# A change to a kernel

A Trainium2 kernel in Tile for eight cores. Each change is traced through the code before it is run; then its result is given, and at the end why.

## The inputs

From the reference program:

~~~python
kernel_name = 'mk_macaron_d1_jaxref_r4_709d52'
~~~

The reference program's inputs, by name, type and shape, before any split over the cores:

~~~text
L0_attn_hidden_states: bfloat16 [1, 2048, 512]
L0_attn_Wq: bfloat16 [512, 768]
L0_attn_Wk: bfloat16 [512, 768]
L0_attn_Wv: bfloat16 [512, 768]
L0_attn_Wa: bfloat16 [512, 6]
L0_attn_Wb: bfloat16 [512, 6]
L0_attn_Wg: bfloat16 [512, 768]
L0_attn_Wo: bfloat16 [768, 512]
L0_attn_conv_q: bfloat16 [768, 4]
L0_attn_conv_k: bfloat16 [768, 4]
L0_attn_conv_v: bfloat16 [768, 4]
L0_attn_rms_w: bfloat16 [128]
L0_ffn_gate_w: bfloat16 [8, 512]
L0_ffn_gate_b: bfloat16 [8]
L0_ffn_bias: bfloat16 [8]
L0_ffn_w1: bfloat16 [8, 352, 512]
L0_ffn_b1: bfloat16 [8, 352]
L0_ffn_w2: bfloat16 [8, 512, 352]
L0_ffn_b2: bfloat16 [8, 512]
~~~

## The kernel

This version passes the check below.

~~~python
import math
from contextlib import ExitStack
import ml_dtypes
import numpy as np
import concourse.bass as bass
from concourse import mybir
from concourse.libnrt import PhysicalAddress
from concourse.replica_groups import get_dma_mask_from_physical, logical_to_physical_core_id
FP32 = mybir.dt.float32
BF16 = mybir.dt.bfloat16
U32 = mybir.dt.uint32
ACT = mybir.ActivationFunctionType
ALU = mybir.AluOpType
ENG = mybir.EngineType
NC = 8
T = 256
D = 512
E = 8
H = 352
EH = E * H
NJ = EH // 128
NB = NJ // 2
W1P = ((0, 2), (2, 4), (4, 7), (7, 11))
W2P = ((0, 6), (6, 11))
MAGIC = 12582912.0
EPS = 1e-5
MESH = ("core_a", "core_b", "hbm")
def input_shard_spec():
    return {
        "L0_attn_hidden_states": (None, MESH, None),
        "L0_ffn_w1": ("hbm", None, ("core_a", "core_b")),
        "L0_ffn_w2": ("hbm", ("core_a", "core_b"), None),
    }
def _consts():
    bf = ml_dtypes.bfloat16
    sel = np.zeros((72, 3, 2, 128), np.float32)
    for i in range(3):
        for h in range(2):
            cols = slice(64 * h, 64 * h + 64)
            sel[2 * i + h, i, 0, cols] = 1.0
            sel[32 + 2 * i + h, i, 0, cols] = 1.0
            sel[64 + 2 * i + h, i, 1, cols] = 1.0
    selE = np.zeros((8, 2, 128), np.float32)
    for e in range(E):
        selE[e, e // 4, 32 * (e % 4) : 32 * (e % 4) + 32] = 1.0
    cf = np.zeros((128, 144), np.float32)
    cf[:, 0:128] = np.eye(128)
    pp = np.arange(128) % 64
    inv = (1.0 / 10000.0 ** ((2.0 * pp).astype(np.float32) / np.float32(128))).astype(np.float32)
    cf[:, 128] = (inv.astype(np.float64) / (2 * math.pi)).astype(np.float32)
    cf[:, 129] = math.pi / 2
    cf[:, 130] = EPS
    cf[:, 132] = 1.0 / cf[:, 128]
    cf[:, 136:144] = np.arange(8)
    carry = np.zeros((NC, 128, 16), np.float32)
    halo = np.zeros((NC, 24, 3), np.float32)
    for r in range(NC):
        carry[r, :, 0:r] = 1.0
        carry[r, :, 8 + r : 16] = 1.0
        if r > 0:
            for i in range(3):
                halo[r, (r - 1) * 3 + i, i] = 1.0
    idb = np.zeros((128, 258), np.float32)
    idb[:, 0:128] = np.eye(128)
    idb[:, 128:256] = -np.eye(128)
    idb[0:64, 256] = 1.0
    idb[64:128, 257] = 1.0
    return idb.astype(bf), sel.astype(bf), selE.astype(bf), cf, carry, halo.astype(bf)
def kernel(tc, ins, outs):
    nc = tc.nc
    g = lambda n: ins["L0_" + n]
    x_d = g("attn_hidden_states")
    out = outs[0]
    id_np, sel_np, selE_np, cf_np, carry_np, halo_np = _consts()
    id_d = nc.inline_tensor(id_np, name="id_tab")
    sel_d = nc.inline_tensor(sel_np, name="sel_tab")
    selE_d = nc.inline_tensor(selE_np, name="selE_tab")
    cf_d = nc.inline_tensor(cf_np, name="cf_tab")
    carry_d = nc.inline_tensor(carry_np, name="carry_tab")
    halo_d = nc.inline_tensor(halo_np, name="halo_tab")
    with ExitStack() as es:
        cst = es.enter_context(tc.tile_pool(name="cst", bufs=1))
        wp = es.enter_context(tc.tile_pool(name="wp", bufs=1))
        act = es.enter_context(tc.tile_pool(name="act", bufs=1))
        wk = es.enter_context(tc.tile_pool(name="wk", bufs=2))
        ps = es.enter_context(tc.tile_pool(name="ps", bufs=4, space=bass.MemoryType.PSUM))
        pst = es.enter_context(tc.tile_pool(name="pst", bufs=2, space=bass.MemoryType.PSUM))
        psy = es.enter_context(tc.tile_pool(name="psy", bufs=1, space=bass.MemoryType.PSUM))
        wes = ExitStack()
        raww = wes.enter_context(tc.tile_pool(name="raww", bufs=1))
        w1T = [wp.tile([128, 8, b - a, 128], BF16, name=f"w1T{a}") for a, b in W1P]
        w2T = [wp.tile([128, 8, b - a, 128], BF16, name=f"w2T{a}") for a, b in W2P]
        hbuf = cst.tile([24, D], BF16, name="hbuf")
        cbuf = [cst.tile([128, 8, 3], FP32, name=f"cbuf{n}") for n in range(3)]
        every = act.tile([128, 7, 2, D], BF16, name="every")
        cce = ExitStack()
        cc = cce.enter_context(
            tc.collective(replica_groups=[list(range(8))], shared_outs=[t[:] for t in w1T + w2T] + [hbuf[:]] + [t[:] for t in cbuf], sems=10)
        )
        s_w1, s_w2, s_halo, s_carry = cc.sems[0:4], cc.sems[4:6], cc.sems[6], cc.sems[7:10]
        es.enter_context(tc.manual_schedule(engines={ENG.PE, ENG.Pool, ENG.DVE, ENG.Activation}))
        x0 = act.tile([128, 2, D], BF16, name="x0")
        xv = x_d[0].rearrange("(t p) d -> p t d", p=128)
        w1o = raww.tile([128, NB, 128], BF16, name="w1o")
        w1v = g("ffn_w1")[:, :, :].rearrange("e h d -> (e h) d").rearrange("(p j) d -> p j d", j=NB)
        idt = cst.tile([128, 258], BF16, name="idt")
        ident = idt[:, 0:128]
        nident = idt[:, 128:256]
        blk2 = idt[:, 256:258]
        w2o = raww.tile([128, 4, H], BF16, name="w2o")
        gw_n = cst.tile([8, D], BF16, name="gw_n")
        gb = cst.tile([128, 2, 8], BF16, name="gb")
        b1n = cst.tile([128, 2, NB], BF16, name="b1n")
        b2 = cst.tile([128, D], BF16, name="b2")
        cf = cst.tile([128, 144], FP32, name="cf")
        selE = cst.tile([128, 2, 128], BF16, name="selE")
        sel = cst.tile([128, 3, 2, 128], BF16, name="sel")
        cmz = cst.tile([128, 2, 128], BF16, name="cmz")
        wz = cst.tile([128, 512], BF16, name="wz")
        nc.vector.memset(wz[:], 1.0)
        nc.vector.memset(cmz[:], 0.0)
        nc.vector.memset(selE[:], 0.0)
        nc.sync.dma_start(out=idt[:, 0:128], in_=id_d[:, 0:128])
        nc.scalar.dma_start(out=w1o[:, 0:2], in_=w1v[:, 0:2])
        nc.sync.dma_start(out=x0[:, 0], in_=xv[:, 0])
        nc.scalar.dma_start(out=x0[:, 1], in_=xv[:, 1])
        nc.sync.dma_start(out=w1o[:, 2:11], in_=w1v[:, 2:11])
        nhalf = cst.tile([128, 1], FP32, name="nhalf")
        nc.gpsimd.memset(nhalf[:], -0.5)
        nc.gpsimd.memset(b2[:], 0.0)
        nc.gpsimd.memset(sel[:], 0.0)
        nc.sync.dma_start(out=gw_n[:], in_=g("ffn_gate_w")[:, :])
        nc.sync.dma_start(out=gb[:, 0], in_=g("ffn_gate_b")[:].rearrange("(o e) -> o e", o=1).to_broadcast([128, 8]))
        nc.sync.dma_start(out=gb[:, 1], in_=g("ffn_bias")[:].rearrange("(o e) -> o e", o=1).to_broadcast([128, 8]))
        nc.sync.dma_start(out=cf[:], in_=cf_d[:, :])
        nc.sync.dma_start(out=b1n[:], in_=g("ffn_b1")[:, :].flatten().rearrange("(h p j) -> p h j", h=2, j=NB))
        nc.sync.dma_start(out=selE[0:8], in_=selE_d[:, :, :])
        nc.sync.dma_start(out=b2[0:8], in_=g("ffn_b2")[:, :])
        wab = cst.tile([128, 2, 4, 6], BF16, name="wab")
        cw = cst.tile([128, 3, 3, 2, 4], BF16, name="cw")
        rw = cst.tile([128, 2], BF16, name="rw")
        hsel = cst.tile([24, 3], BF16, name="hsel")
        cmask = cst.tile([128, 16], FP32, name="cmask")
        for i, n in enumerate(("q", "k", "v")):
            nc.sync.dma_start(
                out=cw[:, i], in_=g("attn_conv_" + n)[:, :].rearrange("(i p e) k -> p i e k", i=3, p=128)
            )
        for i, n in enumerate(("Wa", "Wb")):
            nc.sync.dma_start(out=wab[:, i], in_=g("attn_" + n)[:, :].rearrange("(k p) c -> p k c", p=128))
        for b in range(2):
            nc.sync.dma_start(out=rw[64 * b : 64 * b + 64], in_=g("attn_rms_w")[:].rearrange("(p e) -> p e", e=2))
        nc.sync.dma_start(out=sel[0:72], in_=sel_d[:, :, :, :])
        nc.sync.dma_start(out=idt[:, 128:258], in_=id_d[:, 128:258])
        pid = nc.sync.partition_id()
        nc.sync.dma_start(out=hsel[:], in_=halo_d[bass.ds(pid, 1), :, :].rearrange("o p k -> p (o k)"))
        nc.sync.dma_start(out=cmask[:], in_=carry_d[bass.ds(pid, 1), :, :].rearrange("o p k -> p (o k)"))
        dum = cst.tile([8, 4], BF16, name="dum")
        nc.scalar.activation(dum[:, 0:1], wz[0:8, 0:1], ACT.Silu)
        class LN:
            def __init__(self, xin):
                self.xin = xin
            def bn(self):
                self.st = wk.tile([128, 6], FP32, tag="st", name="st")
                nc.vector.bn_stats(self.st[:], self.xin)
            def rest(self):
                self.mv = wk.tile([128, 2], FP32, tag="mv", name="mv")
                nc.vector.bn_aggr(self.mv[:], self.st[:])
                ve = wk.tile([128, 1], FP32, tag="ve", name="ve")
                nc.vector.tensor_scalar_add(ve[:], self.mv[:, 1:2], EPS)
                self.rs = wk.tile([128, 1], FP32, tag="rs", name="rs")
                nc.gpsimd.tensor_tensor(out=self.rs[:], in0=ve[:], in1=nhalf[:], op=ALU.pow)
            def rest_act(self):
                self.mv = wk.tile([128, 2], FP32, tag="mv", name="mv")
                nc.vector.bn_aggr(self.mv[:], self.st[:])
                sd = wk.tile([128, 1], FP32, tag="sd", name="sd")
                nc.scalar.activation(sd[:], self.mv[:, 1:2], ACT.Sqrt, bias=cf[:, 130:131])
                self.rs = wk.tile([128, 1], FP32, tag="rs", name="rs")
                nc.vector.reciprocal(self.rs[:], sd[:])
            def stats(self):
                self.bn()
                self.rest()
            def negate(self):
                self.nm = wk.tile([128, 1], FP32, tag="nm", name="nm")
                nc.vector.tensor_scalar(out=self.nm[:], in0=self.mv[:, 0:1], scalar1=-1.0, scalar2=None, op0=ALU.mult)
            def apply_act(self, xn):
                nb = wk.tile([128, 1], FP32, tag="nb", name="nb")
                nc.gpsimd.tensor_mul(nb[:], self.nm[:], self.rs[:])
                nc.scalar.activation(xn, self.xin, ACT.Identity, scale=self.rs[:, 0:1], bias=nb[:, 0:1])
            def apply(self, xn):
                nc.vector.tensor_scalar(
                    out=xn, in0=self.xin, scalar1=self.mv[:, 0:1], scalar2=self.rs[:, 0:1], op0=ALU.subtract, op1=ALU.mult
                )
        def split_hl(y, hi, lo):
            nc.scalar.copy(hi, y)
            nc.vector.tensor_sub(lo, y, hi)
        def transpose_tile(xn, dst, eng=nc.vector.tensor_copy):
            p = pst.tile([128, 1024], BF16, tag="pt", name="pt")
            for k in range(4):
                nc.tensor.transpose(p[:, k * 128 : (k + 1) * 128], xn[:, k * 128 : (k + 1) * 128], ident)
            eng(dst, p[:, 0:512].rearrange("p (k t) -> p k t", k=4))
        w1s = [raww.tile([128, b - a, 128], BF16, name=f"w1s{a}") for a, b in W1P]
        w2s = [raww.tile([128, b - a, 128], BF16, name=f"w2s{a}") for a, b in W2P]
        w2of = w2o[:].rearrange("p e h -> p (e h)")
        def share(src, own, pieces, n, eng, dst, sem):
            lo, hi = pieces[n]
            p = ps.tile([128, 1024], BF16, tag="ps", name="psh")
            for j in range(lo, hi):
                nc.tensor.transpose(p[:, (j - lo) * 128 : (j - lo + 1) * 128], src(j), ident)
            eng(own[n][:], p[:, 0 : 128 * (hi - lo)].rearrange("p (j d) -> p j d", d=128))
            inc = cc.remote_dma_broadcast_einops(dst[n][:], own[n][:], remote_sem=sem[n], repeat="R p j f -> S p R j f")
            cc.wait_inc(sem[n], inc, acquire=[dst[n][:]])
        def share_w1(n, eng):
            share(lambda j: w1o[:, j], w1s, W1P, n, eng, w1T, s_w1)
        def share_w2(n, eng):
            share(lambda j: w2of[:, j::NB], w2s, W2P, n, eng, w2T, s_w2)
        def w1block(n, k):
            j, half = n // 2, n % 2
            for t, (a, b) in zip(w1T, W1P):
                if a <= j < b:
                    return t[:, 2 * k + half, j - a]
        def w2block(n, q):
            j, half = n // 2, n % 2
            for t, (a, b) in zip(w2T, W2P):
                if a <= j < b:
                    return t[:].rearrange("p (q h) j d -> p q h j d", h=2)[:, q, half, j - a]
        gwT = cst.tile([128, 4, 8], BF16, name="gwT")
        b1T = cst.tile([128, 2, NB], FP32, name="b1T")
        def prep_small():
            p_ = pst.tile([128, 1024], BF16, tag="pt", name="pt")
            for k in range(4):
                nc.tensor.transpose(p_[:, k * 8 : k * 8 + 8], gw_n[:, k * 128 : (k + 1) * 128], ident[0:8, 0:8])
            nc.vector.tensor_copy(out=gwT[:].rearrange("p k e -> p (k e)"), in_=p_[:, 0:32])
        class Gate:
            def scores(self, xnT):
                sc = ps.tile([128, 2, 8], FP32, tag="ps", name="sc")
                for t in range(2):
                    for k in range(4):
                        nc.tensor.matmul(
                            sc[:, t], lhsT=xnT[:, k, t * 128 : (t + 1) * 128], rhs=gwT[:, k], start=(k == 0), stop=(k == 3)
                        )
                self.sc = sc
            def pick(self):
                s = wk.tile([128, 2, 8], FP32, tag="s", name="s")
                nc.vector.tensor_add(s[:], self.sc[:], gsum[:].unsqueeze(1).to_broadcast([128, 2, 8]))
                m8 = wk.tile([128, 2, 8], FP32, tag="m8", name="m8")
                i8 = wk.tile([128, 2, 8], U32, tag="i8", name="i8")
                for t in range(2):
                    nc.vector.max(m8[:, t], s[:, t])
                dd = wk.tile([128, 2, 1], FP32, tag="dd", name="dd")
                nc.vector.tensor_sub(dd[:], m8[:, :, 0:1], m8[:, :, 1:2])
                self.th = wk.tile([128, 2, 1], FP32, tag="th", name="th")
                nc.scalar.activation(self.th[:], dd[:], ACT.Tanh, scale=0.5)
                for t in range(2):
                    nc.vector.max_index(i8[:, t], m8[:, t], s[:, t])
                self.i8 = i8
            def onehot(self):
                idf = wk.tile([128, 2, 2], FP32, tag="idf", name="idf")
                nc.vector.tensor_copy(out=idf[:], in_=self.i8[:, :, 0:2])
                self.eq = wk.tile([128, 2, 2, 8], FP32, tag="eq", name="eq")
                nc.vector.tensor_tensor(
                    out=self.eq[:],
                    in0=cf[:, 136:144].unsqueeze(1).unsqueeze(1).to_broadcast([128, 2, 2, 8]),
                    in1=idf[:].unsqueeze(3).to_broadcast([128, 2, 2, 8]),
                    op=ALU.is_equal,
                )
                self.gg = wk.tile([128, 2, 2], FP32, tag="gg", name="gg")
                for u, v in ((0, 0.25), (1, -0.25)):
                    nc.vector.tensor_scalar(
                        out=self.gg[:, :, u : u + 1], in0=self.th[:], scalar1=v, scalar2=0.25, op0=ALU.mult, op1=ALU.add
                    )
            def weigh(self):
                em = wk.tile([128, 2, 2, 8], FP32, tag="em", name="em")
                nc.vector.tensor_mul(em[:], self.eq[:], self.gg[:].unsqueeze(3).to_broadcast([128, 2, 2, 8]))
                nc.vector.tensor_add(cmz[:, :, 0:8], em[:, :, 0], em[:, :, 1])
            def comb(self):
                self.combT = wk.tile([128, T], BF16, tag="combT", name="combT")
                p = ps.tile([128, 1024], BF16, tag="ps", name="pc")
                for t in range(2):
                    nc.tensor.transpose(p[:, t * 128 : (t + 1) * 128], cmz[:, t], ident)
                nc.vector.tensor_copy(out=self.combT[:], in_=p[:, 0:256])
                self.cbt = act.tile([128, 2, T], BF16, tag="cbt", name="cbt")
            def bcast(self):
                p = ps.tile([128, 2, T], FP32, tag="ps", name="pb")
                for u in range(2):
                    nc.tensor.matmul(p[:, u], lhsT=selE[:, u], rhs=self.combT[:], start=True, stop=True)
                nc.vector.tensor_copy(out=self.cbt[:], in_=p[:])
        def scale_h(h, cbt, j):
            nc.vector.tensor_mul(h[:, 2 * j : 2 * j + 2], h[:, 2 * j : 2 * j + 2], cbt[:])
        phs = {}
        def up_mm(j, xnT, s=slice(0, T)):
            if j not in phs:
                phs[j] = ps.tile([128, 2, T], FP32, tag="ps", name="ph")
            for u in range(2):
                for k in range(4):
                    nc.tensor.matmul(
                        phs[j][:, u, s], lhsT=w1block(2 * j + u, k), rhs=xnT[:, k, s], start=(k == 0), stop=(k == 3)
                    )
        def up_act(j, h):
            p = phs.pop(j)
            for u in range(2):
                nc.scalar.activation(h[:, 2 * j + u], p[:, u], ACT.Silu, bias=b1T[:, u, j : j + 1])
        def down(t, h, y, lo, hi):
            for n in range(lo, hi):
                nc.tensor.matmul(
                    y[:], lhsT=h[:, n, t * 128 : (t + 1) * 128], rhs=w2block(n, slice(0, 4)), start=False, stop=(n == NJ - 1)
                )
        def down_half(t, n, h, y, lo, hi):
            for j in range(lo, hi):
                nc.tensor.matmul(
                    y, lhsT=h[:, j, t * 128 : (t + 1) * 128], rhs=w2block(j, slice(2 * n, 2 * n + 2)), start=False, stop=(j == NJ - 1)
                )
        def bias(t, combT, y, first):
            nc.tensor.matmul(y[:], lhsT=combT[:, t * 128 : (t + 1) * 128], rhs=b2[:], start=first, stop=False)
        def warm(n):
            p = pst.tile([128, 512], FP32, tag="pt", name="pwarm")
            for _ in range(n):
                nc.tensor.matmul(p[:], lhsT=wz[:, 0:128], rhs=wz[:], start=True, stop=True)
        def warm_in(n):
            p = ps.tile([128, 512], FP32, tag="ps", name="pwarm")
            for _ in range(n):
                nc.tensor.matmul(p[:], lhsT=wz[:, 0:128], rhs=wz[:], start=True, stop=True)
        def send(oc, n, t, c):
            for arm in tc.SwitchCoreId([ENG.Pool], n=256):
                rank = arm.logical % 8
                peers = [logical_to_physical_core_id(arm.logical - rank + r, arm.node_id_4) for r in range(8)]
                masks = [get_dma_mask_from_physical(q, peers[0]) for q in peers]
                if rank == 0:
                    oc.wait_entry_barrier(synchronizes=[every[:, :, t, c]])
                    oc.wait_inc(oc.sems[n], sum(bin(m).count("1") for m in masks[1:]), acquire=[every[:, :, t, c]])
                    continue
                dst = PhysicalAddress.from_phys(peers[0], node_id=arm.node_id_4)
                oc.remote_dma(
                    every[:, rank - 1, t, c],
                    x3[:, t, c],
                    remote_sem=oc.sems[n],
                    pid=dst.pnc,
                    routing_id=dst.rid,
                    dma_engine_mask=masks[rank],
                )
        xnT = act.tile([128, 4, T], BF16, tag="xnT", name="xnT")
        xn = [wk.tile([128, D], BF16, tag="xn", name="xn") for t in range(2)]
        h = act.tile([128, NJ, T], BF16, tag="h", name="h")
        gt = Gate()
        done = 0
        ln = [LN(x0[:, t]) for t in range(2)]
        warm(4)
        share_w1(0, nc.scalar.copy)
        ya = [psy.tile([128, T], FP32, tag=f"y{n}", name=f"ya{n}") for n in range(2)]
        y1 = pst.tile([128, D], FP32, tag="pt", name="y1")
        cols = [slice(0, 256), slice(256, 512)]
        warm_in(1)
        for y, c in zip(ya, cols):
            nc.tensor.matmul(y[:], lhsT=ident, rhs=x0[:, 0, c], start=True, stop=False)
        warm_in(1)
        ln[0].stats()
        share_w1(1, nc.scalar.copy)
        nc.scalar.dma_start(out=w2o[:], in_=g("ffn_w2")[:, :, :].rearrange("e p h -> p e h"))
        ln[1].bn()
        ln[0].apply(xn[0][:])
        ln[1].rest()
        share_w1(2, nc.scalar.copy)
        share_w1(3, nc.scalar.copy)
        transpose_tile(xn[0], xnT[:, :, 0:128])
        nc.tensor.matmul(y1[:], lhsT=ident, rhs=x0[:, 1], start=True, stop=False)
        warm_in(1)
        ln[1].apply(xn[1][:])
        up_mm(0, xnT, slice(0, 128))
        transpose_tile(xn[1], xnT[:, :, 128:256])
        up_mm(1, xnT, slice(0, 128))
        prep_small()
        up_mm(0, xnT, slice(128, 256))
        up_mm(1, xnT, slice(128, 256))
        nc.vector.tensor_copy(out=b1T[:], in_=b1n[:])
        up_act(0, h)
        up_act(1, h)
        gsum = cst.tile([128, 8], FP32, name="gsum")
        nc.vector.tensor_add(gsum[:], gb[:, 0], gb[:, 1])
        def ldw(nm):
            t = wp.tile([128, 4, 768], BF16, name=nm)
            nc.gpsimd.dma_start(out=t[:], in_=g("attn_" + nm)[:, :].rearrange("(k p) c -> p k c", p=128))
            return t
        for j in range(2, NB):
            up_mm(j, xnT)
            up_act(j, h)
            if j == 2:
                gt.scores(xnT)
                gt.pick()
                gt.onehot()
                gt.weigh()
            if j == 3:
                share_w2(0, nc.scalar.copy)
            if j == 4:
                share_w2(1, nc.scalar.copy)
                wk_, wq, wv, wg = ldw("Wk"), ldw("Wq"), ldw("Wv"), ldw("Wg")
            if j == 4:
                gt.comb()
            if j == 5:
                gt.bcast()
            if j >= 6:
                for _ in range(2):
                    if done < j:
                        scale_h(h, gt.cbt, done)
                        done += 1
        while done < NB:
            scale_h(h, gt.cbt, done)
            done += 1
        cwf = cst.tile([128, 12, 4], FP32, name="cwf")
        cwv = cwf[:].rearrange("p (i c) k -> p i c k", c=4)
        nc.gpsimd.tensor_copy(out=cwv[:, :, 0], in_=cw[:, 1, :, 0])
        nc.gpsimd.tensor_scalar(out=cwv[:, :, 1], in0=cw[:, 0, :, 0], scalar1=-1.0, scalar2=None, op0=ALU.mult)
        nc.gpsimd.tensor_copy(out=cwv[:, :, 2:4], in_=cw[:, 2])
        diag = wp.tile([128, 12, 4, 128], BF16, name="diag")
        nc.gpsimd.affine_select(
            out=diag[:].rearrange("p c k m -> p (c k) m"),
            in_=cwf[:].rearrange("p c k -> p (c k)").unsqueeze(2).to_broadcast([128, 48, 128]),
            pattern=[[0, 48], [-1, 128]],
            compare_op=ALU.is_equal,
            fill=0.0,
            base=0,
            channel_multiplier=1,
        )
        wabx = cst.tile([128, 4, 128], BF16, name="wabx")
        nc.gpsimd.memset(wabx[:], 0.0)
        nc.gpsimd.tensor_copy(out=wabx[:, :, 0:6], in_=wab[:, 0])
        nc.gpsimd.tensor_copy(out=wabx[:, :, 32:38], in_=wab[:, 0])
        nc.gpsimd.tensor_copy(out=wabx[:, :, 64:70], in_=wab[:, 1])
        zer = cst.tile([128, T], BF16, name="zer")
        nc.gpsimd.memset(zer[:], 0.0)
        cmT = cst.tile([128, T], BF16, name="cmT")
        nc.gpsimd.memset(cmT[:], 0.0)
        ca = cst.tile([128, 6, 9], FP32, name="ca")
        cd = cst.tile([128, 6, 9], FP32, name="cd")
        nc.gpsimd.memset(ca[:], 0.0)
        nc.gpsimd.memset(cd[:], 0.0)
        rwf = cst.tile([128, 2], FP32, name="rwf")
        nc.gpsimd.tensor_copy(out=rwf[:], in_=rw[:])
        wes.close()
        att = es.enter_context(tc.tile_pool(name="att", bufs=1, reuse_waits="tile"))
        xT = att.tile([128, 4, T + 3], BF16, name="xT")
        xn2 = att.tile([128, 2, D], BF16, name="xn2")
        x1h = act.tile([128, 2, D], BF16, name="x1h")
        x1l = act.tile([128, 2, D], BF16, name="x1l")
        bias(1, gt.combT, y1, False)
        for y, c in zip(ya, cols):
            nc.tensor.matmul(y[:], lhsT=gt.combT[:, 0:128], rhs=b2[:, c], start=False, stop=False)
        down(1, h, y1, 0, NJ)
        ln = LN(y1[:])
        ln.stats()
        ln.negate()
        ln.apply_act(xn2[:, 1])
        inc = cc.remote_dma_broadcast_einops(
            hbuf[:], xn2[125:128, 1], remote_sem=s_halo, repeat="R p f -> S (R p) f"
        )
        cc.wait_inc(s_halo, inc, acquire=[hbuf[:]])
        wo = wp.tile([128, 3, 2, D], BF16, name="wo")
        nc.gpsimd.dma_start(out=wo[:], in_=g("attn_Wo")[:, :].rearrange("(i p e) n -> p i e n", i=3, p=128))
        for j in range(16):
            for n in range(2):
                down_half(0, n, h, ya[n][:], j, j + 1)
        transpose_tile(xn2[:, 1], xT[:, :, 3 + 128 : 3 + 256])
        split_hl(y1[:], x1h[:, 1], x1l[:, 1])
        sta = wk.tile([128, 2, 6], FP32, tag="sta", name="sta")
        for n in range(2):
            down_half(0, n, h, ya[n][:], 16, NJ)
            nc.vector.bn_stats(sta[:, n], ya[n][:])
        ln = LN(ya[1][:])
        ln.st = sta
        ln.rest()
        raw = att.tile([128, 12, T + 3], BF16, name="raw")
        srcs = [c for i in range(3) for c in ((wk_, 256 * i), (wq, 256 * i), (wv, 256 * i), (wv, 256 * i + 1))]
        def proj(grp, lo, hi):
            p = ps.tile([128, 512], FP32, tag="ps", name="pr")
            n = hi - lo
            pv = p[:, 0 : 3 * n].rearrange("p (c n) -> p c n", c=3)
            for u in range(3):
                w, off = srcs[3 * grp + u]
                end = 256 * (off // 256 + 1)
                for k in range(4):
                    nc.tensor.matmul(pv[:, u], lhsT=w[:, k, off:end:2], rhs=xT[:, k, lo:hi], start=(k == 0), stop=(k == 3))
            nc.scalar.activation(raw[:, 3 * grp : 3 * grp + 3, lo:hi], pv, ACT.Copy, scale=cf[:, 128:129])
        sg = att.tile([128, 3, 2, T], BF16, name="sg")
        def gate(i, t):
            s = slice(128 * t, 128 * t + 128)
            p = ps.tile([128, 2, 128], FP32, tag="ps", name="pg")
            for e in range(2):
                for k in range(4):
                    nc.tensor.matmul(
                        p[:, e],
                        lhsT=wg[:, k, 256 * i + e : 256 * (i + 1) : 2],
                        rhs=xT[:, k, 3 + 128 * t : 131 + 128 * t],
                        start=(k == 0),
                        stop=(k == 3),
                    )
            nc.scalar.activation(sg[:, i, :, s], p[:], ACT.Silu)
        def apply_halves(ln, ys, xn):
            nb = wk.tile([128, 1], FP32, tag="nb", name="nb")
            nc.vector.scalar_tensor_tensor(
                out=nb[:], in0=ln.mv[:, 0:1], scalar=-1.0, in1=ln.rs[:], op0=ALU.mult, op1=ALU.mult
            )
            nc.scalar.activation(xn[:, 0:256], ys[0][:], ACT.Identity, scale=ln.rs[:, 0:1], bias=nb[:, 0:1])
            ln.xin = ys[1][:]
            ln.apply(xn[:, 256:512])
        def transpose_halves(xn):
            ts = [
                pst.tile([128, 1024], BF16, tag="pt", name="pta"),
                ps.tile([128, 1024], BF16, tag="ps", name="ptb"),
            ]
            for n in range(2):
                for k in range(2):
                    at = 256 * n + 128 * k
                    nc.tensor.transpose(ts[n][:, 128 * k : 128 * k + 128], xn[:, at : at + 128], ident)
            return [t[:, 0:256].rearrange("p (k t) -> p k t", k=2) for t in ts]
        proj(0, 131, 259)
        apply_halves(ln, ya, xn2[:, 0])
        proj(1, 131, 259)
        proj(2, 131, 259)
        p = ps.tile([128, 4, 4], FP32, tag="ps", name="phl")
        for k in range(4):
            nc.tensor.matmul(p[:, k, 0:3], lhsT=hbuf[:, k * 128 : (k + 1) * 128], rhs=hsel[:], start=True, stop=True)
        nc.vector.tensor_copy(out=xT[:, :, 0:3], in_=p[:, :, 0:3])
        ta, tb = transpose_halves(xn2[:, 0])
        nc.scalar.copy(xT[:, 0:2, 3:131], ta)
        nc.vector.tensor_copy(out=xT[:, 2:4, 3:131], in_=tb)
        proj(3, 131, 259)
        for n, c in enumerate(cols):
            split_hl(ya[n][:], x1h[:, 0, c], x1l[:, 0, c])
        csb = att.tile([128, 3, 2, T], BF16, name="csb")
        pk = [att.tile([128, 3], FP32, name=f"pk{n}") for n in range(3)]
        rs_ = {}
        hh = act.tile([128, NJ * T], BF16, tag="h", name="hh")
        mm = hh[:, 0 : 12 * T].rearrange("p (m i e t) -> p m i e t", m=2, i=3, e=2)
        loc = att.tile([128, 3, 2, T], FP32, name="loc")
        vv = att.tile([128, 3, 2, T], BF16, name="vv")
        def conv(c, p, start, stop):
            for k in range(4):
                nc.tensor.matmul(
                    p, lhsT=diag[:, c, k], rhs=raw[:, c, k : k + T], start=start and k == 0, stop=stop and k == 3
                )
        def angle(i):
            p = ps.tile([128, 512], FP32, tag="ps", name="pd")
            conv(4 * i, p[:, 0:T], True, False)
            conv(4 * i + 1, p[:, 0:T], False, True)
            kk = wk.tile([128, T], FP32, tag="kk", bufs=3, name="kk")
            nc.scalar.activation(kk[:], p[:, 0:T], ACT.Copy, bias=MAGIC)
            return p, kk
        def reduce_angle(i, u):
            p, kk = u
            r = wk.tile([128, T], FP32, tag="r", bufs=3, name="r")
            nc.vector.scalar_tensor_tensor(
                out=r[:], in0=kk[:], scalar=MAGIC, in1=p[:, 0:T], op0=ALU.subtract, op1=ALU.subtract
            )
            rs_[i] = r
        def trig(i):
            r = rs_[i]
            ra = wk.tile([128, T], FP32, tag="ra", name="ra")
            nc.scalar.activation(ra[:], r[:], ACT.Abs)
            nc.scalar.activation(csb[:, i, 1], r[:], ACT.Sin, scale=-2 * math.pi)
            nc.scalar.activation(csb[:, i, 0], ra[:], ACT.Sin, scale=-2 * math.pi, bias=cf[:, 129:130])
        def vconv(i):
            p = ps.tile([128, 2, T], FP32, tag="ps", name="pv")
            for e in range(2):
                conv(4 * i + 2 + e, p[:, e], True, True)
            return p
        def mix(i):
            for m in range(2):
                nc.vector.tensor_mul(mm[:, m, i], vv[:, i], csb[:, i, m].unsqueeze(1).to_broadcast([128, 2, T]))
        def write(i):
            p = ps.tile([128, 2, T], FP32, tag="ps", name="pw")
            nc.tensor.matmul(p[:, 0], lhsT=ident, rhs=mm[:, 0, i, 0], start=True, stop=False)
            nc.tensor.matmul(p[:, 0], lhsT=nident, rhs=mm[:, 1, i, 1], start=False, stop=True)
            nc.tensor.matmul(p[:, 1], lhsT=ident, rhs=mm[:, 0, i, 1], start=True, stop=False)
            nc.tensor.matmul(p[:, 1], lhsT=ident, rhs=mm[:, 1, i, 0], start=False, stop=True)
            return p
        def scan(i, p, a, es_=(0, 1)):
            for e in es_:
                nc.vector.tensor_tensor_scan(loc[:, i, e], a[:, 0], p[:, e], initial=0.0, op0=ALU.mult, op1=ALU.add)
        def decay(i, tag):
            p = psy.tile([128, 2, T], FP32, tag=tag, name="pdc")
            nc.tensor.matmul(p[:, 0], lhsT=sel[:, i, 0], rhs=abT[:], start=True, stop=True)
            nc.tensor.matmul(p[:, 1], lhsT=sel[:, i, 1], rhs=abT[:], start=True, stop=True)
            be = wk.tile([128, T], BF16, tag="be", bufs=3, name="be")
            nc.scalar.activation(be[:], p[:, 1], ACT.Copy, scale=cf[:, 132:133])
            a = wk.tile([128, 1, T], FP32, tag="alS", bufs=3, name="alS")
            nc.scalar.copy(a[:, 0], p[:, 0])
            return a, be
        def strength(i, p, be):
            nc.vector.tensor_mul(vv[:, i], p[:], be[:].unsqueeze(1).to_broadcast([128, 2, T]))
        def scale_wo(i):
            for e in range(2):
                nc.gpsimd.tensor_scalar(
                    out=wo[:, i, e], in0=wo[:, i, e], scalar1=rwf[:, e : e + 1], scalar2=None, op0=ALU.mult
                )
        scale_wo(0)
        scale_wo(1)
        proj(0, 0, 131)
        pab = ps.tile([128, T], FP32, tag="ps", name="pab")
        for k in range(4):
            nc.tensor.matmul(pab[:], lhsT=wabx[:, k], rhs=xT[:, k, 3:], start=(k == 0), stop=(k == 3))
        th = att.tile([128, T], FP32, name="tha")
        nc.scalar.activation(th[:], pab[:], ACT.Tanh, scale=0.5)
        proj(1, 0, 131)
        al32 = att.tile([128, T], FP32, name="al32")
        nc.vector.tensor_scalar(out=al32[:], in0=th[:], scalar1=0.5, scalar2=0.5, op0=ALU.mult, op1=ALU.add)
        abT = att.tile([128, T], BF16, name="abT")
        nc.vector.tensor_copy(out=abT[:], in_=al32[:])
        nc.vector.tensor_sub(abT[32:64], al32[32:64], abT[32:64])
        u0 = angle(0)
        proj(2, 0, 131)
        d0, be0 = decay(0, "y1")
        reduce_angle(0, u0)
        cum32 = att.tile([64, T], FP32, name="cum32")
        nc.vector.tensor_tensor_scan(cum32[:], al32[0:64], zer[0:64], initial=1.0, op0=ALU.mult, op1=ALU.add)
        trig(0)
        nc.vector.tensor_copy(out=cmT[0:64], in_=cum32[:])
        nc.gpsimd.tensor_sub(cmT[32:64], cum32[32:64], cmT[32:64])
        scale_wo(2)
        v0 = vconv(0)
        u1 = angle(1)
        strength(0, v0, be0)
        mix(0)
        proj(3, 0, 131)
        reduce_angle(1, u1)
        w0 = write(0)
        trig(1)
        locv = loc[:].rearrange("p i e t -> p (i e) t")
        def share_tail(g):
            nc.vector.tensor_copy(out=pk[g][:, 0:2], in_=locv[:, 2 * g : 2 * g + 2, T - 1])
            inc = cc.remote_dma_broadcast_einops(cbuf[g][:], pk[g][:], remote_sem=s_carry[g], repeat="R p f -> S p R f")
            cc.wait_inc(s_carry[g], inc, acquire=[cbuf[g][:]])
        pal = {}
        cr = att.tile([128, 6, 9], FP32, name="cr")
        def state(g):
            lo, hi, n = 2 * g, 2 * g + 2, 2
            nc.vector.tensor_mul(
                cd[:, lo:hi, 1:9],
                cbuf[g][:, :, 0:n].rearrange("p r c -> p c r"),
                cmask[:, 0:8].unsqueeze(1).to_broadcast([128, n, 8]),
            )
            nc.vector.tensor_tensor(
                out=ca[:, lo:hi, 1:9].rearrange("p (i e) r -> p i e r", e=2),
                in0=cbuf[g][:, :, n : n + n // 2].rearrange("p r c -> p c r").unsqueeze(2).to_broadcast([128, n // 2, 2, 8]),
                in1=cmask[:, 8:16].unsqueeze(1).unsqueeze(1).to_broadcast([128, n // 2, 2, 8]),
                op=ALU.max,
            )
            nc.vector.tensor_tensor_scan(
                cr[:, lo:hi].rearrange("p c r -> p (c r)"),
                ca[:, lo:hi].rearrange("p c r -> p (c r)"),
                cd[:, lo:hi].rearrange("p c r -> p (c r)"),
                initial=0.0,
                op0=ALU.mult,
                op1=ALU.add,
            )
        ot = att.tile([128, 3, 2, T], BF16, name="ot")
        sq = hh[:, 12 * T : 18 * T].rearrange("p (i e t) -> p i e t", i=3, e=2)
        og = att.tile([128, 3, 2, T], BF16, name="og")
        def fix(i):
            for e in range(2):
                c = 2 * i + e
                nc.vector.scalar_tensor_tensor(
                    out=ot[:, i, e], in0=pal[i], scalar=cr[:, c, 8:9], in1=loc[:, i, e], op0=ALU.mult, op1=ALU.add
                )
        q = pst.tile([128, 3, 2, 2], FP32, tag="pt", name="pss")
        def square(i):
            if i == 2:
                nc.scalar.activation(sq[:, i, 0], ot[:, i, 0], ACT.Square)
                nc.vector.tensor_mul(sq[:, i, 1], ot[:, i, 1], ot[:, i, 1])
            else:
                nc.scalar.activation(sq[:, i], ot[:, i], ACT.Square)
        def norm(i):
            for t in range(2):
                for e in range(2):
                    nc.tensor.matmul(
                        q[:, i, t], lhsT=sq[:, i, e, t * 128 : (t + 1) * 128], rhs=blk2, start=(e == 0), stop=(e == 1)
                    )
            ms = wk.tile([128, 2, 2], FP32, tag="ms", name="ms")
            nc.scalar.activation(ms[:], q[:, i], ACT.Sqrt, scale=1.0 / 128, bias=cf[:, 130:131])
            return ms
        def invert(ms):
            r = wk.tile([128, 2, 2], BF16, tag="rr", name="rr")
            with nc.allow_low_precision(reason="bf16 operand of the output projection"):
                nc.vector.reciprocal(r[:], ms[:])
            return r
        def spread(r):
            rx = wk.tile([128, 2, 2, 64], BF16, tag="rx", name="rx")
            nc.vector.tensor_copy(out=rx[:], in_=r[:].unsqueeze(3).to_broadcast([128, 2, 2, 64]))
            return rx
        def turn(rx):
            p = ps.tile([128, T], FP32, tag="ps", name="prb")
            for t in range(2):
                nc.tensor.matmul(
                    p[:, t * 128 : (t + 1) * 128], lhsT=rx[:, t].rearrange("p h f -> p (h f)"), rhs=ident, start=True, stop=True
                )
            return p
        def norm_mul(i, p, lo=0, hi=T):
            o = og[:, i, :, lo:hi]
            nc.vector.tensor_mul(o, o, p[:, lo:hi].unsqueeze(1).to_broadcast([128, 2, hi - lo]))
        def oproj(i, t):
            for y, c in yo[t]:
                for e in range(2):
                    nc.tensor.matmul(
                        y, lhsT=og[:, i, e, t * 128 : (t + 1) * 128], rhs=wo[:, i, e, c], start=False, stop=(i + e == 3)
                    )
        d1, be1 = decay(1, "y0")
        pc3 = pst.tile([128, 512], FP32, tag="pt", name="pc3")
        for i in range(3):
            nc.tensor.matmul(pc3[:, i : i + 1], lhsT=sel[:, i, 0], rhs=cmT[:, T - 1 : T], start=True, stop=True)
        for i in range(3):
            nc.scalar.copy(pk[i][:, 2:3], pc3[:, i : i + 1])
        scan(0, w0, d0)
        share_tail(0)
        v1 = vconv(1)
        u2 = angle(2)
        strength(1, v1, be1)
        mix(1)
        d2, be2 = decay(2, "y1")
        pa = psy.tile([128, T], FP32, tag="y0", name="pc0")
        nc.tensor.matmul(pa[:], lhsT=sel[:, 0, 0], rhs=cmT[:], start=True, stop=True)
        pal[0] = pa[:]
        v2 = vconv(2)
        reduce_angle(2, u2)
        state(0)
        fix(0)
        w1_ = write(1)
        trig(2)
        scan(1, w1_, d1, (0,))
        strength(2, v2, be2)
        mix(2)
        scan(1, w1_, d1, (1,))
        gate(0, 0)
        gate(0, 1)
        nc.gpsimd.tensor_mul(og[:, 0], ot[:, 0], sg[:, 0])
        gate(1, 1)
        gate(1, 0)
        square(0)
        w2_ = write(2)
        share_tail(1)
        gate(2, 1)
        gate(2, 0)
        scan(2, w2_, d2)
        m0 = norm(0)
        share_tail(2)
        pa = ps.tile([128, 2, T], FP32, tag="ps", name="pcm")
        for i in (1, 2):
            nc.tensor.matmul(pa[:, i - 1], lhsT=sel[:, i, 0], rhs=cmT[:], start=True, stop=True)
            pal[i] = pa[:, i - 1]
        ya = [psy.tile([128, T], FP32, tag=f"y{n}", name=f"ya{n}") for n in range(2)]
        y1 = pst.tile([128, D], FP32, tag="pt", name="yo1")
        yo = [[(ya[0][:], slice(0, 256)), (ya[1][:], slice(256, 512))], [(y1[:], slice(0, 512))]]
        for t in range(2):
            for y, c in yo[t]:
                nc.tensor.matmul(y, lhsT=ident, rhs=x1h[:, t, c], start=True, stop=False)
                nc.tensor.matmul(y, lhsT=ident, rhs=x1l[:, t, c], start=False, stop=False)
        def idle(n):
            for _ in range(n):
                nc.tensor.matmul(y1[:], lhsT=zer[:, 0:128], rhs=wz[:], start=False, stop=False)
        idle(1)
        x2 = act.tile([128, 2, D], FP32, name="x2")
        xnT = act.tile([128, 4, T], BF16, tag="xnT", name="xnT2")
        xn = [wk.tile([128, D], BF16, tag="xn", name="xn") for t in range(2)]
        state(1)
        fix(1)
        r0 = invert(m0)
        nc.gpsimd.tensor_mul(og[:, 1], ot[:, 1], sg[:, 1])
        state(2)
        cce.close()
        rx0 = spread(r0)
        idle(1)
        p0 = turn(rx0)
        square(1)
        m1 = norm(1)
        fix(2)
        idle(1)
        nc.gpsimd.tensor_mul(og[:, 2], ot[:, 2], sg[:, 2])
        r1 = invert(m1)
        square(2)
        m2 = norm(2)
        rx1 = spread(r1)
        p1 = turn(rx1)
        norm_mul(0, p0)
        oproj(0, 0)
        r2 = invert(m2)
        rx2 = spread(r2)
        p2 = turn(rx2)
        for t in range(2):
            norm_mul(1, p1, 128 * t, 128 * t + 128)
            norm_mul(2, p2, 128 * t, 128 * t + 128)
            for i in (1, 2) if t == 0 else (0, 1, 2):
                oproj(i, t)
        x3 = act.tile([128, 2, D], BF16, name="x3")
        h = act.tile([128, NJ, T], BF16, tag="h", name="h2")
        sta = wk.tile([128, 2, 6], FP32, tag="sta", name="sta")
        for n in range(2):
            nc.vector.bn_stats(sta[:, n], ya[n][:])
        la = LN(None)
        la.st = sta
        la.rest_act()
        warm_in(3)
        apply_halves(la, ya, xn[0])
        lb = LN(y1[:])
        lb.bn()
        ta, tb = transpose_halves(xn[0])
        nc.scalar.copy(xnT[:, 0:2, 0:128], ta)
        nc.vector.tensor_copy(out=xnT[:, 2:4, 0:128], in_=tb)
        lb.rest_act()
        nc.scalar.activation(dum[:, 2:3], lb.mv[0:8, 0:1], ACT.Silu)
        lb.apply(xn[1][:])
        nc.gpsimd.memset(every[:], 0.0)
        NF = 4
        for j in range(NF):
            if j == 3:
                transpose_tile(xn[1], xnT[:, :, 128:256])
            up_mm(j, xnT, slice(0, 128))
        gt = Gate()
        for j in range(NF):
            up_mm(j, xnT, slice(128, 256))
            up_act(j, h)
            if j == 2:
                gt.scores(xnT)
                gt.pick()
                gt.onehot()
                gt.weigh()
        done = 0
        for j in range(NF, NB):
            up_mm(j, xnT)
            up_act(j, h)
            if j < NF + 2:
                for y, c in yo[j - NF]:
                    nc.scalar.copy(x2[:, j - NF, c], y)
            if j == 5:
                gt.comb()
            if j == 6:
                gt.bcast()
            if j >= 7:
                while done < j:
                    scale_h(h, gt.cbt, done)
                    done += 1
                    if j < NB - 1 and done % 3 == 0:
                        break
        while done < NB:
            scale_h(h, gt.cbt, done)
            done += 1
        oc = es.enter_context(tc.collective(replica_groups=[list(range(8))], shared_outs=[every[:]], sems=3))
        ov = out[0].rearrange("(r t p) d -> t p r d", t=2, p=128)
        def finish_part(n, t, c, y):
            nc.vector.tensor_add(x3[:, t, c], y[:, c], x2[:, t, c])
            send(oc, n, t, c)
            nc.scalar.dma_start(out=ov[t][:, 0, c], in_=x3[:, t, c])
            nc.sync.dma_start(out=ov[t][:, 1:8, c], in_=every[:, :, t, c])
        y0 = psy.tile([128, D], FP32, tag="y0", name="y0")
        bias(0, gt.combT, y0, True)
        down(0, h, y0, 0, NJ)
        finish_part(0, 0, slice(0, D), y0)
        y1 = psy.tile([128, D], FP32, tag="y1", name="y1")
        y1b = ps.tile([128, D], FP32, tag="ps", name="y1b")
        for y, c in ((y1, slice(0, 256)), (y1b, slice(256, 512))):
            nc.tensor.matmul(y[:, c], lhsT=gt.combT[:, 128:256], rhs=b2[:, c], start=True, stop=False)
        for n, y in ((0, y1), (1, y1b)):
            c = cols[n]
            down_half(1, n, h, y[:, c], 0, NJ)
            finish_part(1 + n, 1, c, y)
~~~

## The check

Each version is built for the chip and then run in the instruction-level simulator with its race detector on. The run must end, and the outputs must be finite and agree with the reference within bounds. A version can fail by a data race, a semaphore race, a deadlock, NaN or inf, wrong values, a read of memory that it has not written, or a refusal by the build. The simulator fills memory that was never written with NaN and refuses most reads of bytes that still belong to an earlier tile. Tile gives a tile its slot at its first write; tiles of one tag take their slots in the order in which the code first writes them, while other ready work may be reordered; a deadlock over slots is found when the kernel is built. The race detector takes semaphore waits and drains, with what follows from them, as order. Queue order serves between TensorE's matmuls and transposes, except in the row-tile case below; on another engine it does not order a compute instruction's write after an earlier compute instruction's read, whatever the distance. It also counts as data races, when nothing orders them, two engines on one PSUM bank and 32-partition quadrant, reads included; two matmuls from different row tiles of one tiling mode into one bank and quadrant; and two Pool instructions in which different Q7 cores both read or both write the same 16 partitions, the cores being counted from each operand's start partition. A wait on an engine's compute instruction covers its earlier compute instructions. Most reads of SBUF or PSUM bytes last written under another tensor's name are refused, padding included.

## Change 1, to the kernel above

~~~diff
--- before.py
+++ after.py
@@ -624,24 +624,26 @@
         trig(1)
         locv = loc[:].rearrange("p i e t -> p (i e) t")
         def share_tail(g):
-            nc.vector.tensor_copy(out=pk[g][:, 0:2], in_=locv[:, 2 * g : 2 * g + 2, T - 1])
+            nc.gpsimd.tensor_copy(out=pk[g][:, 0:2], in_=locv[:, 2 * g : 2 * g + 2, T - 1])
             inc = cc.remote_dma_broadcast_einops(cbuf[g][:], pk[g][:], remote_sem=s_carry[g], repeat="R p f -> S p R f")
             cc.wait_inc(s_carry[g], inc, acquire=[cbuf[g][:]])
         pal = {}
         cr = att.tile([128, 6, 9], FP32, name="cr")
-        def state(g):
+        def tails(g):
             lo, hi, n = 2 * g, 2 * g + 2, 2
-            nc.vector.tensor_mul(
+            nc.gpsimd.tensor_mul(
                 cd[:, lo:hi, 1:9],
                 cbuf[g][:, :, 0:n].rearrange("p r c -> p c r"),
                 cmask[:, 0:8].unsqueeze(1).to_broadcast([128, n, 8]),
             )
-            nc.vector.tensor_tensor(
+            nc.gpsimd.tensor_tensor(
                 out=ca[:, lo:hi, 1:9].rearrange("p (i e) r -> p i e r", e=2),
                 in0=cbuf[g][:, :, n : n + n // 2].rearrange("p r c -> p c r").unsqueeze(2).to_broadcast([128, n // 2, 2, 8]),
                 in1=cmask[:, 8:16].unsqueeze(1).unsqueeze(1).to_broadcast([128, n // 2, 2, 8]),
                 op=ALU.max,
             )
+        def state(g):
+            lo, hi = 2 * g, 2 * g + 2
             nc.vector.tensor_tensor_scan(
                 cr[:, lo:hi].rearrange("p c r -> p (c r)"),
                 ca[:, lo:hi].rearrange("p c r -> p (c r)"),
@@ -712,6 +714,7 @@
         u2 = angle(2)
         strength(1, v1, be1)
         mix(1)
+        tails(0)
         d2, be2 = decay(2, "y1")
         pa = psy.tile([128, T], FP32, tag="y0", name="pc0")
         nc.tensor.matmul(pa[:], lhsT=sel[:, 0, 0], rhs=cmT[:], start=True, stop=True)
@@ -739,6 +742,7 @@
         scan(2, w2_, d2)
         m0 = norm(0)
         share_tail(2)
+        tails(1)
         pa = ps.tile([128, 2, T], FP32, tag="ps", name="pcm")
         for i in (1, 2):
             nc.tensor.matmul(pa[:, i - 1], lhsT=sel[:, i, 0], rhs=cmT[:], start=True, stop=True)
@@ -753,30 +757,33 @@
         def idle(n):
             for _ in range(n):
                 nc.tensor.matmul(y1[:], lhsT=zer[:, 0:128], rhs=wz[:], start=False, stop=False)
-        idle(1)
+        idle(4)
         x2 = act.tile([128, 2, D], FP32, name="x2")
         xnT = act.tile([128, 4, T], BF16, tag="xnT", name="xnT2")
         xn = [wk.tile([128, D], BF16, tag="xn", name="xn") for t in range(2)]
         state(1)
         fix(1)
+        rb0 = wk.tile([128, T], BF16, tag="rb0", name="rb0")
         r0 = invert(m0)
+        tails(2)
+        cce.close()
         nc.gpsimd.tensor_mul(og[:, 1], ot[:, 1], sg[:, 1])
         state(2)
-        cce.close()
         rx0 = spread(r0)
         idle(1)
         p0 = turn(rx0)
         square(1)
+        nc.scalar.copy(rb0[:], p0[:])
         m1 = norm(1)
         fix(2)
-        idle(1)
+        idle(2)
         nc.gpsimd.tensor_mul(og[:, 2], ot[:, 2], sg[:, 2])
         r1 = invert(m1)
         square(2)
         m2 = norm(2)
         rx1 = spread(r1)
         p1 = turn(rx1)
-        norm_mul(0, p0)
+        norm_mul(0, rb0)
         oproj(0, 0)
         r2 = invert(m2)
         rx2 = spread(r2)
~~~

### Trace

1. The hunks, in order.
 - `share_tail(g)`: the copy of `locv[:, 2g:2g+2, T-1]` into `pk[g][:, 0:2]` moves from DVE to Pool.
 - The old `state(g)` is split. `tails(g)` holds the multiply into `cd` and the max into `ca`, now on Pool. `state(g)` keeps the DVE scan into `cr`.
 - `tails(0)` is called after `mix(1)`, `tails(1)` after `share_tail(2)`, and `tails(2)` after `invert(m0)`.
 - `idle(1)` becomes `idle(4)` and a later `idle(1)` becomes `idle(2)`. Both touch PSUM tile `y1` (tag `pt`).
 - New tile `rb0`, [128, 256] BF16, tag `rb0` in `wk`.
 - `cce.close()` moves from after `state(2)` to after `tails(2)`.
 - New `nc.scalar.copy(rb0[:], p0[:])` after `square(1)`, and `norm_mul(0, rb0)` replaces `norm_mul(0, p0)`.

2. The Pool copy in `share_tail`. The Trainium skill's PSUM page says GpSimd cannot touch PSUM, so both sides must be in SBUF. `loc = att.tile([128, 3, 2, T], FP32...)` and `pk = [att.tile([128, 3], FP32...)]` are both SBUF. For g=0 the source is rows 0 and 1 of the flattened (i e) axis at column 255, shape [128, 2], and the destination is [128, 2]. For g=2 the rows are 4 and 5, and loc has 6 rows. The bytes are written by `scan(i, ...)` for e in (0, 1). For g=1, both `scan(1, w1_, d1, (0,))` and `scan(1, w1_, d1, (1,))` precede `share_tail(1)`; for g=2, `scan(2, w2_, d2)` precedes `share_tail(2)`. The DVE to Pool dependency is through tracked tiles, so a semaphore is generated. Column 2 of pk comes from `nc.scalar.copy(pk[i][:, 2:3], pc3[:, i : i + 1])`, before the first share. The broadcast therefore reads three written columns, from two engines, with both tracked.

3. Operands of `tails`. n=2, so the multiply reads `cbuf[g][:, :, 0:2]` as [128, 2, 8] and `cmask[:, 0:8]` broadcast to [128, 2, 8], and writes `cd[:, lo:hi, 1:9]`, [128, 2, 8]. The max writes `ca` viewed as [128, 1, 2, 8] from `cbuf[g][:, :, 2:3]` broadcast to the same shape, with `cmask[:, 8:16]` likewise. All are FP32 SBUF tiles with three free dimensions at most and start partition 0. Would max be illegal on Pool? GpSimd's selection table in the Trainium skill names elementwise add, mul and max as slower there, not impossible. The shapes are those the DVE took, and FP32 multiply and max yield the same values.

4. Who writes `ca` and `cd` before the scan? Pool memsets both to zero in full, including column 0, before `wes.close()`. `tails(g)` fills columns 1 to 8 of rows 2g and 2g+1. `state(g)` scans rows lo:hi, 18 elements flattened, with column 0 at zero restarting the recurrence. Calls: `tails(0)` precedes `state(0)`, `tails(1)` precedes `state(1)`, and `tails(2)` precedes `state(2)`. Is `tails(1)` a write over what `state(0)` reads? Rows 2:4 against rows 0:2, so the bytes are disjoint. The Pool memset and the Pool write start at the same partition, so core k keeps the same 16 partitions in both, and the cross-core Pool hazard does not arise.

5. Pool now waits on the incoming carries. Can this deadlock across the eight cores? Under `manual_schedule` Pool runs in code order: copy for share 0, `tails(0)`, the `og[:, 0]` multiply, copy for share 1, copy for share 2, `tails(1)`, `tails(2)`, the `og[:, 1]` multiply. `tails(0)` needs share 0 from every core. Each core's share 0 precedes its own `tails(0)` and needs `scan(0, ...)`, `pc3` and `cmT`. The latter needs `nc.gpsimd.tensor_sub(cmT[32:64], ...)`, earlier on Pool. Thus no core's share 0 stands behind another's `tails(0)`. `tails(1)` waits on share 1, and both remaining shares are already ahead of it in the stream. If Pool also issues the broadcasts, that order is equally acyclic.

6. Within one core: does anything needed by a Pool entry depend on a later Pool entry? The `og[:, 0]` multiply needs `ot` from `fix(0)`, which needs `state(0)`, which needs `tails(0)`, which is earlier on Pool. Share 1 needs `scan(1)`, which needs `write(1)` and `mix(1)`; on DVE these stand around `state(0)` and `fix(0)`, which need only `tails(0)`. `state(1)` on DVE comes after `scan(2, ...)` and needs `tails(1)`, after share 2 on Pool, which needs `scan(2)`. `state(2)` needs `tails(2)`, which precedes the `og[:, 1]` multiply that waits for `fix(1)`. The chain only goes forward.

7. Moving `cce.close()`. Which accesses of the collective's buffers lie after the new place? `cbuf` is read only in `tails`, whose last call is just above. `hbuf` was consumed at the `phl` matmuls. `state(2)` reads `ca`, `cd` and writes `cr`, none of them in `shared_outs`. The `w1T` and `w2T` pieces are read in the second FFN, which was after the close before and still is. All ten semaphores have their `wait_inc` registered before: s_carry[2] in `share_tail(2)`. The internals of the close are not printed; no printed access to a carry remains after it.

8. The idle matmuls. `y1[:]` was opened by `nc.tensor.matmul(y, lhsT=ident, rhs=x1h[:, t, c], start=True...)` over all 512 columns. Each idle multiplies `zer` (memset to 0) by `wz` (1.0), with start=False, so it adds 0. The totals go from 3 to 7 matmuls before the output projection. Is y1 read by another engine meanwhile? Its first reader is `lb.bn()`, after `oproj(i, 1)`. Nothing collides.

9. `rb0`. Growth is two slots of 512 bytes. A rough per-partition sum: wp about 86 KiB, act 40, cst near 11, att near 35, wk below 20, under 200 KiB against about 208 usable. Its writer is the scalar copy of [128, 256] from FP32 PSUM p0 to BF16 SBUF, and p0 is fully written by both matmuls of `turn(rx0)`. Does rounding change values? `r` is already BF16 and rx copies it; each product with the identity selects one BF16 value, so the cast is exact.

10. ACT order: `square(1)`, the rb0 copy, then the Sqrt of `norm(1)`. PE order: idle, `turn(rx0)`, then norm(1)'s matmuls. The copy needs `turn(rx0)`, which needs `spread(r0)`, on DVE behind `state(2)`. `state(2)` needs `tails(2)`, which needs remote carries only. `square(1)` needs `fix(1)`, before `state(2)` on DVE. No engine waits on something behind its own wait.

11. PSUM slots. p0's last reader is now ACT, earlier in the code than the old DVE reader. Tag `ps` has four slots; p1, p2 and the following `warm_in` tile are taken in the same order, so an earlier release cannot create a slot cycle. `norm_mul(0, rb0)` indexes `p[:, lo:hi]` on an SBUF tile: [128, 256], unsqueezed to [128, 2, 256], start partition 0 like `og`. The tile `og[:, 0]` was written by Pool long before.

12. Weighing. No fault was found. The riskiest new access is Pool's read of `cbuf[g]` in `tails`, fed by remote writes; it is closed by `cc.wait_inc(s_carry[g], inc, acquire=[cbuf[g][:]])` ahead of each call, with the last read placed before `cce.close()`. The residual doubt is the unprinted behaviour of the close and of Pool's max in the builder. The forecast is that the version passes.

Verdict before the run: it passes the check (chance of passing: 87 in 100).

### Result

The version was refused by the build.

~~~text
AssertionError: tensor_tensor on nc.gpsimd: max with in0 dt.float32, in1 dt.float32 and out dt.float32 has no Pool-engine datapath: with a floating-point out the Pool engine runs only pow, or add, subtract and mult on floating-point inputs (neuron-cc: NCC_IBIR766 "the Pool engine only supports pow/add/subtract/mult for float TensorTensor", or NCC_IXCG966 / NCC_IXCG083 when in0 is a 32- or 64-bit integer); use nc.vector.tensor_tensor
~~~

## Trying a fix

The message names a Pool `max` with in0, in1 and out all float32. The Pool engine runs a floating-point tensor_tensor only as pow, add, subtract or mult. In `tails(g)` the change turned `nc.vector.tensor_tensor` into `nc.gpsimd.tensor_tensor` with `op=ALU.max`; `cbuf`, `cmask` and `ca` are FP32, so that line is the refused one. The other moved lines are a copy in `share_tail` and a multiply into `cd`, and the remaining float tensor_tensor calls on Pool are pow, subtract and mult. A repair has to take the maximum on VectorE. It is kept inside `tails(g)`: placed in `state(g)`, the third maximum would read `cbuf[2]` after the moved `cce.close()`. The copy and the multiply stay on Pool.

~~~diff
--- before.py
+++ after.py
@@ -637,5 +637,5 @@
                 cmask[:, 0:8].unsqueeze(1).to_broadcast([128, n, 8]),
             )
-            nc.gpsimd.tensor_tensor(
+            nc.vector.tensor_tensor(
                 out=ca[:, lo:hi, 1:9].rearrange("p (i e) r -> p i e r", e=2),
                 in0=cbuf[g][:, :, n : n + n // 2].rearrange("p r c -> p c r").unsqueeze(2).to_broadcast([128, n // 2, 2, 8]),
~~~

VectorE ran this maximum before the change, with the same operands. The new risk is its earlier place: VectorE now waits for carries 0, 1 and 2 at the three `tails` calls. Each core's scan for the awaited share stands earlier in its VectorE order, and the Pool copy stands before the matching multiply, so no cycle forms. Tracked tiles order the Pool multiply before the scan. What remains is a second fault hidden by the build's refusal, such as one in the early close. Chance of passing: 87 in 100.

The patched version passed the check.

The run confirms that with the maximum on VectorE the version builds and passes; it was not run on a chip. It is a cure that gives up one Pool instruction of `tails`. "A repair has to take the maximum on VectorE" is false: `cmask[:, 0:8]` and `cmask[:, 8:16]` are complementary 0/1 masks and the carried decay products lie between 0 and 1, so a multiply by the first mask and an add of 1 where the second is set could give `ca` on Pool too. No run tested the maximum after `cce.close()`.

## Why change 1 failed

The rule that decides the case comes from the build's message: Pool has no datapath for a floating-point maximum of two tensors, so the operation itself is refused, whatever its shapes, schedule or semaphores. Before the change these lines were safe because the maximum stood on `nc.vector`. The neighbouring `nc.gpsimd.tensor_mul` into `cd` is a multiply, which Pool accepts.

On a chip. The build refuses this version, so no program exists and nothing reaches a chip.

The trace in hindsight. Step 3 was wrong. It asked whether max is illegal on Pool and closed with "GpSimd's selection table in the Trainium skill names elementwise add, mul and max as slower there, not impossible." That table row recommends VectorE for such work; it does not list the ops that Pool's tensor_tensor accepts. The matching shapes and the values that DVE had produced say nothing of Pool's datapath. The line to stop at was `op=ALU.max` under `nc.gpsimd.tensor_tensor`. No other Pool call between two tensors in the kernel used max, so the kernel offered no support for it; the exact op list comes from the message.

Step 5 holds. `cc.wait_inc` itself executes nothing by default, but this core's later accesses to `cbuf[g]` wait for the count. Pool's reads in `tails` therefore do wait there, as the step says, and its conclusion that no deadlock arises stands. In the patched version VectorE waits for the same counts at its maximum, and the check found no deadlock. Step 12 named Pool's max as a residual doubt but still forecast a pass.

To carry over. When a floating-point tensor_tensor moves from nc.vector to nc.gpsimd, check its ALU op against Pool's list: pow, add, subtract and mult. Advice that an op is slow on Pool does not show that Pool accepts it.
